# A change to a kernel

A Trainium2 kernel in raw Bass. Each change is traced through the code before it is run; then its result is given, and at the end why.

## The inputs

From the reference program:

~~~python
kernel_name = 'mk_adj_preln_d2_adj_r2_a79ab7'
~~~

The reference program's inputs, by name, type and shape:

~~~text
x: float32 [16, 512, 128]
adj: float32 [512, 512]
L0_gnn_alpha_train: float32 [512]
L0_gnn_w: float32 [128, 128]
L0_gnn_d: float32 [128]
L0_gnn_fc_in_w: float32 [128, 128]
L0_gnn_fc_in_b: float32 [128]
L1_gnn_W: float32 [128, 384]
~~~

## The kernel

This version passes the check below. Parts that the changes do not touch are left out, as marked.

~~~python
from collections import namedtuple
from contextlib import ExitStack
import concourse.bass as bass
from concourse import mybir
F32 = mybir.dt.float32
F32R = mybir.dt.float32r
ALU = mybir.AluOpType
ACT = mybir.ActivationFunctionType
B, N, D = 16, 512, 128
HEADS = 4
HD = D // HEADS
T = N // 128
# ... lines 13 to 19 left out
SCALE = float(HD) ** -0.5
CW = D + 1
CREDIT = 1
WARM_START = 20
LOOP_BATCHES = 2
def wait(eng, sem, value):
    if isinstance(value, int) and value <= 0:
        return
    eng.wait_ge(sem, value)
# ... lines 29 to 32 left out
def settle(eng, waits_met):
    eng.sem_inc(waits_met, 1)
def batch_of(ap, b):
    return ap[b:b + 1] if isinstance(b, int) else ap[bass.ds(b, 1)]
# ... lines 37 to 39 left out
def split3(eng, psum, pairs, first=True, last=True):
    mm = None
    for n, ((lh, ll), (rh, rl)) in enumerate(pairs):
        eng.matmul(psum, lh, rh, start=(first and n == 0), stop=False)
        eng.matmul(psum, lh, rl, start=False, stop=False)
        mm = eng.matmul(psum, ll, rh, start=False, stop=(last and n == len(pairs) - 1))
# ... lines 46 to 86 left out
        self.waits_met = self.norm.waits_met = sem("waits_met")
# ... lines 88 to 95 left out
def first_norm_dve(dve, ln, g, b, part):
    n = GB * g + b
    def src(t):
# ... lines 99 to 124 left out
def setup_block(nc, ctx, x, adj, alpha, w, d, fcw, fcb, wqkv, keep, ln):
    def sb(name, shape, dt=F32):
        return ctx.enter_context(nc.sbuf_tensor(name, shape, dt))
    def sem(name):
        return ctx.enter_context(nc.semaphore(name))
# ... lines 130 to 149 left out
    ps_p = [ctx.enter_context(nc.psum_tensor(f"ps_p{i}", [128, 512], F32)) for i in range(4)]
    ps_c = ctx.enter_context(nc.psum_tensor("ps_c", [128, 3, 512], F32))
    ps_w = ctx.enter_context(nc.psum_tensor("ps_w", [128, 512], F32))
# ... lines 153 to 155 left out
    p_done, ph_done, pl_done = (sem(n) for n in ("p_done", "ph_done", "pl_done"))
# ... lines 157 to 162 left out
    ident = keep["ident"]
# ... lines 164 to 230 left out
    def _(dve):
# ... lines 232 to 243 left out
        for t in range(T):
            dve.wait_ge(adj_in[t], 16)
            dst = p_nat[:, t, :].rearrange("p (u q) -> p u q", u=T)
            src = a_nat[:, t, :].rearrange("p (q u) -> p u q", u=T)
# ... lines 248 to 264 left out
        def low(k, m):
# ... lines 266 to 268 left out
        def step(n):
# ... lines 270 to 274 left out
            for s in range(1, n + 2, 3):
                k = min(3, n + 2 - s)
                last = dve.tensor_tensor(new[:, s:s + k, :],
# ... lines 278 to 299 left out
    def _(pe):
# ... lines 301 to 316 left out
        def power(k, m):
            pe.wait_ge(pow_l, (k - 1) * T + m + 1)
            rows = slice(m * 128, (m + 1) * 128)
            high, low = keep["pH"][k - 1], keep["pL"][k - 1]
# ... lines 321 to 327 left out
            for c in range(T):
                pe.wait_ge(pow_l, (k - 1) * T + c + 1)
                mm = pe.matmul(ps_p[m][:, :], p_h[:, c, rows], low[:, c, :], start=False, stop=(c == T - 1))
            mm.then_inc(pow_mm, 1)
        for n in range(STEPS):
            if n:
                pe.wait_ge(coef_done, n)
            for s in range(1, n + 2, 3):
                k = min(3, n + 2 - s)
                mm = pe.matmul(ps_c[:, (s - 1) // 3, 0:k * CW], q_sb[:, :],
# ... lines 338 to 341 left out
        for j in range(2):
            for m in range(T):
                for part in ("pH", "pL"):
                    mm = pe.matmul(ps_w[0:3, :], pick[:, j, :], keep[part][j][:, m, :],
# ... lines 346 to 362 left out
def ode_stage(nc, ctx, sem, x, adj, x1_dram, qk_dram, v_dram, keep, ln):
    def sb(name, shape, dt=F32):
        return ctx.enter_context(nc.sbuf_tensor(name, shape, dt))
    def bank(name):
        return ctx.enter_context(nc.psum_tensor(name, [128, 512], F32))
# ... lines 368 to 393 left out
    ident = keep["ident"]
    waits_met = ln.waits_met
    ln2n.waits_met = waits_met
# ... lines 397 to 408 left out
        sem(n) for n in ("tail_st", "tail_var", "tail_std", "tail_rs", "tail_sh"))
# ... lines 410 to 415 left out
    BACK_BANKS = [*ps_k, *ps_u]
    NK = len(BACK_BANKS)
# ... lines 418 to 489 left out
    def group(g, steps, prev=True, following=True):
        def back(pair, lo, hi):
# ... lines 492 to 513 left out
    def run(eng, steps):
        group(0, steps, prev=False)
        with eng.Fori(1, NG - 1) as g:
            group(g, steps)
        group(NG - 1, steps, following=False)
        steps.tail()
    def last_group(g):
        return isinstance(g, int) and g == LAST
    def sync(sp):
# ... lines 523 to 530 left out
        def store_x1(g):
            wait(sp, x1_add, T * (g + 1))
            for c in range(GB):
                sp.dma_start(batch_of(x1_dram, GB * g + c).rearrange("o p t d -> p (o t) d"), v[:, 0, :, c, :]).then_inc(x1_out, 16)
        def y_step(g, t):
            if not last_group(g):
                return
            if t == 0:
                wait(sp, ln.u_mm, 3 * B)
                wait(sp, ln.u0l_done, B)
                sp.dma_start(ln.u0[:, :, :, :].rearrange("p b t d -> p b (t d)"),
                             adj.rearrange("(p t) m -> p t m", t=T)).then_inc(keep["adj_in"], 16)
                for s, done in zip((*qk_out, *qk1_out), (16, 16, 32, 32)):
                    wait(sp, s, CREDIT + done * 2 * (LAST - 1))
# ... lines 545 to 548 left out
        def tail():
            def store_qk(b, row, src, done):
                rows = src.shape[1]
                sp.dma_start(batch_of(qk_dram, b)[:, :, row:row + rows, :].rearrange("o p s n -> p (o s) n"),
                             src.bitcast(F32)).then_inc(done, 16)
            wait(sp, x1_add, T * NG)
            for c in range(GB):
                sp.dma_start(batch_of(x1_dram, GB * LAST + c).rearrange("o p t d -> p (o t) d"),
                             v[:, 0, :, c, :]).then_inc(tail_out, 16)
            for item in [*EARLY, *SEQ]:
                if item in REST:
                    kind, c = BACK[item]
                    b = GB * LAST - 2 + c
                    if kind in ("q", "k"):
                        which = 0 if kind == "q" else 1
                        wait(sp, *tail_low(item))
                        if c == 0:
                            store_qk(b, 2 * which, qk[which][:, :, :], qk_out[which])
                        else:
                            for part, src in enumerate((v2_h, v2_l)):
                                store_qk(b, 2 * which + part,
                                         src[:, 2 + which:3 + which, :, :].rearrange("p t b d -> p t (b d)"), qk1_out[which])
                    if kind == "v":
                        wait(sp, *tail_freed(item))
                        src = v_nat[:, :] if c == 0 else x_res[:, :, :].rearrange("p t d -> p (t d)")
                        sp.dma_start(batch_of(v_dram, b).rearrange("o p n -> p (o n)"), src).then_inc(v_out, 16)
                    continue
                kind, c = item
                b = GB * LAST + c
                if kind in ("q", "k"):
                    row = 2 * ("q", "k").index(kind)
                    wait(sp, *tail_low(item))
                    store_qk(b, row, tail_slab(c)[:, row:row + 2, :], tail_out)
                if kind == "v":
                    wait(sp, *tail_freed(item))
                    sp.dma_start(batch_of(v_dram, b).rearrange("o p n -> p (o n)"), tail_v(c)).then_inc(tail_out, 16)
        def back(g, pair, lo, hi):
            for i, (kind, c) in list(enumerate(BACK))[lo:hi]:
                b = 2 * pair + c
                if kind in ("q", "k"):
                    which = 0 if kind == "q" else 1
                    wait(sp, kl_done, len(SPLIT) * (2 * g + pair) + SPLIT.index(i) + 1)
                    if c == 0:
                        dst = batch_of(qk_dram, GB * g + b)[:, :, 2 * which:2 * which + 2, :].rearrange("o p s n -> p (o s) n")
                        sp.dma_start(dst, qk[which][:, :, :].bitcast(F32)).then_inc(qk_out[which], 16)
                    else:
                        for part, src in enumerate(qk_parts(kind, pair, c)):
                            row = 2 * which + part
                            dst = batch_of(qk_dram, GB * g + b)[:, :, row:row + 1, :].rearrange("o p s n -> p (o s n)")
                            sp.dma_start(dst, src.bitcast(F32)).then_inc(qk1_out[which], 16)
                if kind == "v":
                    wait(sp, vn_done, 2 * (2 * g + pair) + c + 1)
                    sp.dma_start(batch_of(v_dram, GB * g + b).rearrange("o p n -> p (o n)"), v_nat[:, :]).then_inc(v_out, 16)
        for s in (*qk_out, *qk1_out, v_out):
            sp.sem_inc(s, CREDIT)
        run(sp, Steps(u=u_step, v=v_step, y=y_step, back=back, tail=tail))
    def gpsimd(pool):
        def v_step(g, b, following):
# ... lines 607 to 613 left out
            pool.tensor_tensor(v[:, 0, :, b, :], v[:, 0, :, b, :], x_res[:, :, :], ALU.add).then_inc(xv_done, 1)
# ... lines 615 to 621 left out
        def tail():
            wait(pool, keep["adj_in"], 16)
            wait(pool, ln.u_mm, 3 * B)
            for t in range(T):
                pool.tensor_scalar(keep["pL"][1][:, t, :].rearrange("p (u q) -> p u q", u=T),
                                   ln.u0[:, t, :, :].rearrange("p t d -> p (t d)").rearrange("p (q u) -> p u q", u=T),
                                   0.0, NEG, ALU.is_equal, ALU.mult).then_inc(keep["mask_done"], 1)
        run(pool, Steps(v=v_step, z=z_step, tail=tail))
    def scalar(act):
        def u_step(g, b, prev):
            for k in range(3):
# ... lines 633 to 635 left out
                act.activation(ut_h[b % 2][:, k, :], u_bank(b, k)[:, :], ACT.Copy).then_inc(uh_done, 1)
# ... lines 637 to 644 left out
        def tail_root(t):
            wait(act, tail_var, t + 1)
            act.activation(std_all[:, GB * t:GB * (t + 1)], mv_all[:, GB * t:GB * (t + 1), 1], ACT.Sqrt,
                           bias=ln2n.eps[:, 0:1]).then_inc(tail_std, 1)
        def tail_relu(t):
            wait(act, tail_sh, t + 1)
            for c in range(GB):
                n = t * GB + c
                act.activation(h2[:, c, t, :], v[:, 0, t, c, :], ACT.Relu, bias=shift_all[:, n:n + 1],
                               scale=std_all[:, n:n + 1]).then_inc(h2_done, 1)
# ... lines 655 to 663 left out
        def tail():
            def high(item):
                if item in EARLY:
                    wait(act, *tail_made(item))
                    kind, c = BACK[item]
                    if c == 0:
                        wait(act, qk_out[0 if kind == "q" else 1], CREDIT + 16 * PR)
                elif item[0] == "t":
# ... lines 672 to 677 left out
                act.activation(tail_out_of(item)[0], tail_bank(item)[:, :], ACT.Copy).then_inc(kh_done, 1)
            def rest_vt(i):
# ... lines 680 to 682 left out
                act.activation(vt[c][:, :], tail_bank(i)[:, :], ACT.Copy).then_inc(vt_done, 1)
            def tail_vt(c):
                wait(act, *tail_made(("vt", c)))
                wait(act, *tail_made(LATE[c] if c < 2 else ("v", c - 2)))
                act.activation(vt[c % 2][:, :], tail_bank(("vt", c))[:, :], ACT.Copy).then_inc(vt_done, 1)
            def rest_v(i):
                wait(act, *tail_made(i))
                if BACK[i][1] == 0:
                    wait(act, v_out, CREDIT + 16 * 2 * PR)
                    act.activation(v_nat[:, :], tail_bank(i)[:, :], ACT.Copy).then_inc(vn_done, 1)
                else:
                    wait(act, xv_done, B)
                    act.activation(x_res[:, :, :].rearrange("p t d -> p (t d)"), tail_bank(i)[:, :], ACT.Copy).then_inc(vn_done, 1)
# ... lines 696 to 713 left out
            act.activation(exp_out[:, :], ln2n.eps[:, 0:1], ACT.Exp).then_inc(exp_ready, 1)
# ... lines 715 to 722 left out
        def v_step(g, b, following):
# ... lines 724 to 732 left out
            for s in qk1_out:
                wait(act, s, CREDIT + 32 * 2 * (g - 1))
            act.activation(v2_h[:, :, b, :], v[:, 2, :, b, :], ACT.Copy).then_inc(v2h_done, 1)
        def z_step(g, t):
            if t == 0 and (not isinstance(g, int) or g != LAST):
                first_norm_act(act, ln, g + 1, GB - 1)
            if t >= 2:
                wait(act, qk1_out[t - 2], CREDIT + 32 * (2 * g - 1))
            wait(act, z_add, T * g + t + 1)
            wait(act, y_mm, T * g)
            act.activation(z_h[:, t, :, :], v[:, 1, t, :, :], ACT.Copy).then_inc(zh_done, 1)
        def back(g, pair, lo, hi):
            pr = 2 * g + pair
            for i, (kind, c) in list(enumerate(BACK))[lo:hi]:
                wait(act, k_mm, NB * pr + i + 1)
                src = BACK_BANKS[i % NK][:, :]
                if kind == "t":
                    if pair:
                        wait(act, k_mm, NB * (pr - 1) + VT[c] + 1)
                    act.activation(ht_h[c][:, :], src, ACT.Copy).then_inc(kh_done, 1)
                elif kind in ("q", "k"):
                    if c == 0:
                        wait(act, qk_out[0 if kind == "q" else 1], CREDIT + 16 * pr)
                    act.activation(qk_parts(kind, pair, c)[0], src, ACT.Copy).then_inc(kh_done, 1)
                elif kind == "vt":
                    if pair:
                        wait(act, k_mm, NB * (pr - 1) + VN[c] + 1)
                    act.activation(vt[c][:, :], src, ACT.Copy).then_inc(vt_done, 1)
                else:
                    wait(act, v_out, CREDIT + 16 * (2 * pr + c))
                    act.activation(v_nat[:, :], src, ACT.Copy).then_inc(vn_done, 1)
        run(act, Steps(u=u_step, v=v_step, back=back, z=z_step, y=y_step, tail=tail))
    def vector(dve):
# ... lines 766 to 792 left out
        def tail_recip(t):
            wait(dve, tail_std, t + 1)
            dve.reciprocal(std_all[:, GB * t:GB * (t + 1)], std_all[:, GB * t:GB * (t + 1)]).then_inc(tail_rs, 1)
            wait(dve, tail_rs, t + 1)
            dve.scalar_tensor_tensor(out=shift_all[:, GB * t:GB * (t + 1)], in0=mv_all[:, GB * t:GB * (t + 1), 0], scalar=-1.0,
                                     in1=std_all[:, GB * t:GB * (t + 1)], op0=ALU.mult, op1=ALU.mult).then_inc(tail_sh, 1)
        def tail():
            def low(item):
                wait(dve, *tail_high(item))
                hi, dst = tail_out_of(item)
                if item not in EARLY and item[0] == "t" and item[1] < 2:
                    wait(dve, *tail_made(VT[item[1]]))
                dve.tensor_tensor(dst, tail_bank(item)[:, :], hi.bitcast(F32), ALU.subtract).then_inc(kl_done, 1)
            def tail_copy_v(c):
                wait(dve, *tail_made(("v", c)))
                dve.tensor_copy(tail_v(c), tail_bank(("v", c))[:, :]).then_inc(tv_done, 1)
            wait(dve, *tail_made(EARLY[2]))
            wait(dve, k_mm, NB * (PR - 1) + VN[0] + 1)
            dve.tensor_copy(vt[0][:, :], tail_bank(EARLY[2])[:, :]).then_inc(rv_done, 1)
            tail_recip(T - 1)
            low(EARLY[0])
            low(EARLY[1])
            low(("t", 0))
            low(EARLY[3])
            low(("t", 1))
            low(EARLY[4])
            low(("q", 0))
            low(("k", 0))
            low(("t", 2))
            low(("q", 1))
            low(("k", 1))
            low(("t", 3))
            tail_copy_v(0)
            low(("q", 2))
            low(("k", 2))
            tail_copy_v(1)
            low(("q", 3))
            low(("k", 3))
            tail_copy_v(2)
            tail_copy_v(3)
        def v_step(g, b, following):
            for t in range(T):
# ... lines 835 to 841 left out
                dve.tensor_tensor(v[:, :, t, b, :], ps_v[t % 2][:, 0:3 * D].rearrange("p (j d) -> p j d", j=3),
                                  keep["g"][:, t, :].rearrange("p (j d) -> p j d", j=3), ALU.add).then_inc(v_add, 1)
# ... lines 844 to 847 left out
        def z_step(g, t):
            wait(dve, z_mm, T * g + t + 1)
            wait(dve, v_add, T * GB * (g + 1))
            dve.tensor_tensor(v[:, 1, t, :, :], ps_z[t % 2][:, :].rearrange("p (b d) -> p b d", b=GB),
                              v[:, 1, t, :, :], ALU.add).then_inc(z_add, 1)
        def y_step(g, t):
            wait(dve, y_mm, T * g + t + 1)
            wait(dve, xv_done, GB * (g + 1))
            dve.tensor_tensor(v[:, 0, t, :, :], ps_z[t % 2][:, :].rearrange("p (b d) -> p b d", b=GB),
                              v[:, 0, t, :, :], ALU.add).then_inc(x1_add, 1)
# ... lines 858 to 861 left out
        def back(g, pair, lo, hi):
            pr = 2 * g + pair
            for i, (kind, c) in list(enumerate(BACK))[lo:hi]:
                if i not in SPLIT:
                    continue
                wait(dve, kh_done, len(SPLIT) * pr + SPLIT.index(i) + 1)
                src = BACK_BANKS[i % NK][:, :]
                if kind == "t":
                    if pair:
                        wait(dve, k_mm, NB * (pr - 1) + VT[c] + 1)
                    dst, high = ht_l[c][:, :], ht_h[c][:, :]
                else:
                    if c == 0:
                        wait(dve, qk_out[0 if kind == "q" else 1], CREDIT + 16 * pr)
                    high, dst = qk_parts(kind, pair, c)
                dve.tensor_tensor(dst, src, high.bitcast(F32), ALU.subtract).then_inc(kl_done, 1)
        run(dve, Steps(u=u_step, v=v_step, back=back, z=z_step, y=y_step, tail=tail))
    def tensor(pe):
        def u_step(g, b, prev):
            nb = GB * g + b
            for k in range(3):
# ... lines 883 to 888 left out
                if k == 0:
                    wait(pe, u0_done, nb + 1)
                    for t in range(T):
                        mm = pe.transpose(ps[:, t * 128:(t + 1) * 128], u0[:, b, t, :], ident[:, :])
                else:
                    wait(pe, u0l_done, nb + 1)
                    mm = split3(pe, ps[:, :], [((u0_h[:, b, m, :], u0_l[:, b, m, :]),
                                                (keep["pH"][k - 1][:, m, :], keep["pL"][k - 1][:, m, :]))
                                               for m in range(T)])
                mm.then_inc(u_mm, 1)
        def v_step(g, b, following):
            nb = GB * g + b
            wait(pe, ul_done, 3 * nb + 3)
            for t in range(T):
                wait(pe, v_add, T * nb + t - 1)
                rows = slice(t * 128, (t + 1) * 128)
                split3(pe, ps_v[t % 2][:, 0:3 * D], [((ut_h[b % 2][:, k, rows], ut_l[b % 2][:, k, rows]),
                                                     (keep["rH"][:, k, :], keep["rL"][:, k, :]))
                                                    for k in range(3)]).then_inc(v_mm, 1)
        def cube(g, t, src_h, src_l, high_done, low_done):
            rows = slice(t * 128, (t + 1) * 128)
            high, low = (keep[part][2] for part in ("pH", "pL"))
            for m in range(T):
                src = src_h[:, m, :, :].rearrange("p b d -> p (b d)")
                if t == 0:
                    high_done(m)
                pe.matmul(ps_z[t % 2][:, :], high[:, m, rows], src, start=(m == 0), stop=False)
                pe.matmul(ps_z[t % 2][:, :], low[:, m, rows], src, start=False, stop=False)
            for m in range(T):
                if t == 0:
                    low_done(m)
                mm = pe.matmul(ps_z[t % 2][:, :], high[:, m, rows], src_l[:, m, :, :].rearrange("p b d -> p (b d)"),
                               start=False, stop=(m == T - 1))
            return mm
# ... lines 923 to 929 left out
        def y_step(g, t):
# ... lines 931 to 936 left out
            if last_group(g) and t == T - 2:
                turn(0)
        def back(g, pair, lo, hi):
            pr = 2 * g + pair
            for i, (kind, c) in list(enumerate(BACK))[lo:hi]:
# ... lines 942 to 944 left out
                elif pair:
                    wait(pe, *freed(max(j for j in range(NB) if j % NK == i), pr - 1))
                if kind == "t":
                    b = 2 * pair + c
                    wait(pe, h2_done, GB * g + b + 1)
                    for t in range(T):
                        mm = pe.transpose(ps[:, t * 128:(t + 1) * 128], h2[:, b, t, :], ident[:, :])
                elif kind == "v":
                    wait(pe, vt_done, 2 * pr + c + 1)
                    for t in range(T):
                        mm = pe.transpose(ps[:, t * 128:(t + 1) * 128], vt[c][:, t * 128:(t + 1) * 128], ident[:, :])
                else:
                    wait(pe, kl_done, len(SPLIT) * pr + c + 1)
                    at = {"q": 0, "k": D, "vt": 2 * D}[kind]
                    mm = split3(pe, ps[:, :], [((keep["wH"][:, at:at + D], keep["wL"][:, at:at + D]),
                                                (ht_h[c][:, :], ht_l[c][:, :]))])
                mm.then_inc(k_mm, 1)
        def turn(t):
            if t == 0:
                for i in (VT[1], SPLIT[-1]):
                    wait(pe, *freed(i, PR - 1))
                wait(pe, v_add, T * B)
            for c in range(GB):
                wait(pe, h2_done, GB * LAST + GB * t + c + 1)
                pe.transpose(HT_BANKS[c][:, t * 128:(t + 1) * 128], h2[:, c, t, :], ident[:, :]).then_inc(tr_mm, 1)
        def tail():
            def make(item, kind, c, high, low):
                ps = tail_bank(item)
                at = {"q": 0, "k": D, "vt": 2 * D}[kind]
                split3(pe, ps[:, :], [((keep["wH"][:, at:at + D], keep["wL"][:, at:at + D]),
                                       (high, low))]).then_inc(k_mm, 1)
            def turn_v(item, src):
                for t in range(T):
                    mm = pe.transpose(tail_bank(item)[:, t * 128:(t + 1) * 128], src[:, t * 128:(t + 1) * 128], ident[:, :])
                mm.then_inc(k_mm, 1)
            def rest(i):
# ... lines 981 to 984 left out
                elif n < 4:
# ... lines 986 to 990 left out
            def seq(item):
                n = SEQ.index(item)
                if n >= len(SEQ_BANKS):
                    wait(pe, *tail_freed(SEQ[n - len(SEQ_BANKS)]))
                else:
                    wait(pe, *tail_freed((EARLY[2], EARLY[3], ("t", 0), ("t", 1), EARLY[4], EARLY[5])[n]))
                if item in LATE:
                    c = BACK[item][1]
                    wait(pe, *tail_freed(VT[c]))
                    turn_v(item, vt[c])
                    return
                kind, c = item
                if kind == "v":
                    wait(pe, *tail_freed(("vt", c)))
                    turn_v(item, vt[c % 2])
                else:
                    wait(pe, *tail_low(("t", c)))
                    make(item, kind, c, *tail_out_of(("t", c)))
            rest(EARLY[0])
            turn(1)
            rest(EARLY[1])
            rest(EARLY[2])
            turn(2)
            rest(EARLY[3])
            rest(EARLY[4])
            rest(EARLY[5])
            turn(3)
            for item in SEQ:
                seq(item)
        run(pe, Steps(u=u_step, v=v_step, back=back, z=z_step, y=y_step, tail=tail))
    return Programs(sync, gpsimd, scalar, vector, tensor)
def load_qk(sp, qk_dram, keep, b, par):
    src = batch_of(qk_dram, b)
    for slot in range(4):
        for st, part in ((keep["q_st"], slot // 2), (keep["k_st"], 2 + slot % 2)):
            sp.dma_start(st[par][HD * slot:HD * (slot + 1), :, :].bitcast(F32),
                         src[:, :, part:part + 1, :].rearrange("o (h e) s n -> e (o s h) n", e=HD)).then_inc(keep["qk_in"][par], 16)
def attention_stage(nc, ctx, sem, x1_dram, qk_dram, v_dram, out, keep):
    def sb(name, shape, dt=F32):
        return ctx.enter_context(nc.sbuf_tensor(name, shape, dt))
    TILES = T * HEADS
# ... lines 1032 to 1047 stand in the diff
    S_BANK = [n % S_BANKS for n in range(TILES - 1)] + [1]
    S_BACK = [next(k for k in range(1, TILES) if S_BANK[n - k] == S_BANK[n]) for n in range(TILES)]
    mask, q_st, k_st = keep["pL"][1][:, :, :].bitcast(F32), keep["q_st"], keep["k_st"]
# ... lines 1051 to 1056 stand in the diff
    o_n = [sb(f"o_n{i}", [128, T * D]) for i in range(2)]
    p_t = [sb(f"p_t{i}", [128, HEADS, T, N]) for i in range(2)]
    ps_s = [ctx.enter_context(nc.psum_tensor(f"ps_s{i}", [128, N], F32)) for i in range(S_BANKS)]
    ps_t = [ctx.enter_context(nc.psum_tensor(f"ps_t{i}", [128, N], F32)) for i in range(T_BANKS)]
    ps_o = ctx.enter_context(nc.psum_tensor("ps_o", [128, N], F32))
    ps_n = ps_o
    ident = keep["ident"]
    waits_met = sem("waits_met2")
    qk_in, mask_done, tail_out = keep["qk_in"], keep["mask_done"], keep["tail_out"]
    TAIL_STORED = 16 * GB * (1 + 2 + 1)
    v_in = [sem(f"v_in{i}") for i in range(2)]
    x_in = [sem(f"x_in{i}") for i in range(2)]
# ... lines 1069 to 1084 stand in the diff
        return t_dve, len(DVE_TILES) * b + DVE_TILES.index(n) + 1
    def tiles_before(n, mine):
        return [(m, COPY_AT[m] // TILES) for m in mine if COPY_AT[m] % TILES == n]
    def copy_tile(eng, m, b, par):
        wait(eng, t_mm, TILES * b + m + 1)
        if m in (ACT_TILES[0], DVE_TILES[0]):
            wait(eng, pv_mm, CREDIT + b - 1)
        it, h = divmod(m, HEADS)
        dst = p_t[par][:, h, :, it * 128:(it + 1) * 128]
        src = ps_t[m % T_BANKS][:, :].rearrange("p (j i) -> p j i", j=T)
        return dst, src
    def sync(sp):
        def load_vx(b, par):
            wait(sp, pv_mm, CREDIT + b - 1)
            sp.dma_start(v_sb[par][:, :, :].rearrange("p t d -> p (t d)"), batch_of(v_dram, b).rearrange("o p n -> p (o n)")).then_inc(v_in[par], 16)
            wait(sp, o_add, CREDIT + b - 1)
            sp.dma_start(x1[par][:, :], batch_of(x1_dram, b).rearrange("o p t d -> p (o t d)")).then_inc(x_in[par], 16)
        def batch(b, par):
            if not (isinstance(b, int) and b in (0, B - 1)):
                wait(sp, s_mm, CREDIT + TILES * b)
                load_qk(sp, qk_dram, keep, b + 1, 1 - par)
            load_vx(b, par)
            if not (isinstance(b, int) and b < 2):
                store(b - 2, par)
        def store(b, par):
            wait(sp, o_add, CREDIT + b + 1)
            sp.dma_start(batch_of(out, b).rearrange("o (p t) d -> p (o t) d", t=T), o_n[par][:, :]).then_inc(o_out[par], 16)
        for s in o_out:
            sp.sem_inc(s, CREDIT)
        for s, value in keep["saved"]:
            wait(sp, s, value)
        batch(0, 0)
        batch(1, 1)
        wait(sp, tail_out, TAIL_STORED)
        with sp.Fori(0, (B - 4) // LOOP_BATCHES) as turn:
            for k in range(LOOP_BATCHES):
# ... lines 1121 to 1195 stand in the diff
            if isinstance(b, int) and b == 0 and n < T_BANKS:
                s, value = keep["bank_free"][S_BANKS + n]
            else:
                s, value = copied(n - T_BANKS, b) if n >= T_BANKS else copied(n - T_BANKS + TILES, b - 1)
            wait(pe, s, value)
            for j in range(T):
# ... lines 1202 to 1225 stand in the diff
                        for m in (ACT_TILES[-1], DVE_TILES[-1]):
                            wait(pe, *copied(m, c))
                        wait(pe, v_in[cp], parity_count(c, cp, 16))
                        wait(pe, o_div, CREDIT + c)
                    cols = slice(HD * hh, HD * (hh + 1))
                    mm = pe.matmul(ps_o[cols, :], v_sb[cp][:, j, cols], p_t[cp][:, hh, j, :],
# ... lines 1232 to 1246 stand in the diff
    qk_dram = nc.dram_tensor("qk_dram", [B, 128, 4, N], F32, kind="Internal").ap()
    v_dram = nc.dram_tensor("v_dram", [B, 128, N], F32, kind="Internal").ap()
    keep = {}
    with ExitStack() as outer:
        keep["ident"] = outer.enter_context(nc.sbuf_tensor("ident", [128, 128], F32))
        keep["pH"] = [outer.enter_context(nc.sbuf_tensor(f"pH{k}", [128, T, N], F32R)) for k in range(3)]
        keep["pL"] = [outer.enter_context(nc.sbuf_tensor(f"pL{k}", [128, T, N], F32R)) for k in range(3)]
        assert HEADS == T
        keep["q_st"], keep["k_st"] = keep["pH"][0::2], keep["pL"][0::2]
        def sem(name):
            return outer.enter_context(nc.semaphore(name))
        for name in ("adj_in", "mask_done", "tail_out"):
            keep[name] = sem("att_" + name)
        keep["qk_in"] = [sem(f"qk_in{i}") for i in range(2)]
        with ExitStack() as kept:
            def sb(name, shape, dt=F32R):
                return kept.enter_context(nc.sbuf_tensor(name, shape, dt))
            keep["rH"], keep["rL"] = sb("rH", [128, 3, 3 * D]), sb("rL", [128, 3, 3 * D])
            keep["wH"], keep["wL"] = sb("wH", [128, 3 * D]), sb("wL", [128, 3 * D])
            keep["g"] = sb("g", [128, T, 3 * D], F32)
            ln = FirstNorm(sb, sem)
            with ExitStack() as ctx:
                setup_block(nc, ctx, x, adj, alpha, w, d, fcw, fcb, wqkv, keep, ln)
            ode_ctx = kept.enter_context(ExitStack())
            ode = ode_stage(nc, ode_ctx, sem, x, adj, x1_dram, qk_dram, v_dram, keep, ln)
        with ExitStack() as ctx:
            attention = attention_stage(nc, ctx, sem, x1_dram, qk_dram, v_dram, out, keep)
            block = ctx.enter_context(nc.Block())
            @block.sync
            def _(sp):
                ode.sync(sp)
                attention.sync(sp)
            @block.gpsimd
            def _(pool):
                ode.gpsimd(pool)
                attention.gpsimd(pool)
            @block.scalar
            def _(act):
                ode.scalar(act)
                attention.scalar(act)
            @block.vector
# ... lines 1288 to 1295 left out
def kernel(**inputs):
# ... lines 1297 to 1305 left out
    args.append(nc.dram_tensor("out_x", (B, N, D), F32, kind="ExternalOutput").ap())
# ... lines 1307 to 1309 left out
~~~

## The check

Each version is built for the chip and then run in the instruction-level simulator with its race detector on. The run must end, and the outputs must be finite and agree with the reference within bounds. A version can fail by a data race, a semaphore race, a deadlock, NaN or inf, wrong values, a read of memory that it has not written, or a refusal by the build. The simulator fills memory that was never written with NaN and refuses most reads of bytes that still belong to an earlier tile.

## Change 1, to the kernel above

~~~diff
--- before.py
+++ after.py
@@ -1032,16 +1032,18 @@
     RING = 8
     LAG = 5
     T_BANKS = 4
-    COPIER = "DDADADADDAAADADA"
+    COPIER = "DDAAADAADDDADADA"
     ACT_TILES = [n for n in range(TILES) if COPIER[n] == "A"]
     DVE_TILES = [n for n in range(TILES) if COPIER[n] == "D"]
-    COPY_AFTER = [2, 1, 1, 1, 0, 2, 0, 3, 2, 1, 1, 1, 2, 0, 2, 0]
+    COPY_AFTER = [3, 3, 0, 0, 0, 2, 0, 3, 1, 1, 1, 0, 2, 0, 2, 0]
     COPY_AT = [n + LAG + after for n, after in enumerate(COPY_AFTER)]
     for mine in (ACT_TILES, DVE_TILES):
         order = [COPY_AT[n] for n in mine]
         assert order == sorted(order) and order[-1] - TILES < order[0]
-    PV_AT = {7: 8, 14: 8}
-    OCOPY_AT, OT_AT, FIN_AT = 14, 15, 15
+    PV_AT = {8: 8, 14: 8}
+    OCOPY_AT, RECIP_AT = 15, 14
+    OT_AT, FIN_AT = 3, 5
+    HALF = N // 2
     assert sum(PV_AT.values()) == HEADS * T and all(n % HEADS == 0 for n in PV_AT.values())
     PV_RANGE = [(sum(PV_AT.get(i, 0) for i in range(n)), sum(PV_AT.get(i, 0) for i in range(n + 1))) for n in range(TILES)]
     S_BANKS = 3
@@ -1051,6 +1053,7 @@
     s_ring = keep["s_ring"]
     low = sb("low", [128, TILES])
     lsum = [sb(f"lsum{i}", [128, TILES]) for i in range(2)]
+    l_rec = sb("l_rec", [128, TILES])
     v_sb = [sb(f"v_sb{i}", [128, T, D]) for i in range(2)]
     x1 = [sb(f"x1_{i}", [128, T * D]) for i in range(2)]
     o_t = sb("o_t", [128, N])
@@ -1069,16 +1072,23 @@
     s_mm, s_max, p_done, t_mm, t_act, t_dve = (sem(n) for n in ("s_mm", "s_max", "p_done", "t_mm", "t_act", "t_dve"))
     pv_mm, o_copy, o_mm, rl_done, o_div, o_add = (sem(n) for n in ("pv_mm", "o_copy", "o_mm", "rl_done", "o_div", "o_add"))
     o_out = [sem(f"o_out{i}") for i in range(2)]
+    last_pv, last_copy, last_turn, last_div, last_add, last_out = (
+        sem(n) for n in ("last_pv", "last_copy", "last_turn", "last_div", "last_add", "last_out"))
+    LAST_B, LAST_PAR = B - 1, (B - 1) % 2
     def run(eng, batch, tail, overlay=False):
         batch(0, 0)
         if overlay:
             for s, value in keep["stored"]:
                 wait(eng, s, value)
-        with eng.Fori(0, (B - 2) // LOOP_BATCHES) as turn:
+        batch(1, 1)
+        with eng.Fori(0, (B - 4) // LOOP_BATCHES) as turn:
             for k in range(LOOP_BATCHES):
-                batch(turn * LOOP_BATCHES + (1 + k), (1 + k) % 2)
-        batch(B - 1, (B - 1) % 2)
-        tail(B, B % 2)
+                batch(turn * LOOP_BATCHES + (2 + k), k % 2)
+        batch(B - 2, 0)
+        batch(B - 1, 1)
+        tail()
+    def started(b, ago):
+        return not (isinstance(b, int) and b < ago)
     def copied(n, b):
         if n in ACT_TILES:
             return t_act, len(ACT_TILES) * b + ACT_TILES.index(n) + 1
@@ -1121,75 +1131,112 @@
                 batch(turn * LOOP_BATCHES + (2 + k), k % 2)
         for b in (B - 2, B - 1):
             batch(b, b % 2)
-        for b in (B - 2, B - 1):
-            store(b, b % 2)
-        for s in o_out:
-            sp.wait_ge(s, CREDIT + 16 * B // 2)
+        store(B - 2, 0)
+        for half in range(2):
+            wait(sp, last_add, half + 1)
+            sp.dma_start(batch_of(out, LAST_B).rearrange("o (p t) d -> p (o t) d", t=T)[:, half * T // 2:(half + 1) * T // 2, :],
+                         o_n[LAST_PAR][:, half * HALF:(half + 1) * HALF].rearrange("p (t d) -> p t d", d=D)).then_inc(last_out, 16)
+        sp.wait_ge(o_out[0], CREDIT + 16 * B // 2)
+        sp.wait_ge(o_out[1], CREDIT + 16 * (B // 2 - 1))
+        sp.wait_ge(last_out, 32)
     def parity_count(b, par, each):
         if isinstance(b, int):
             return each * (b // 2 + 1)
         assert each % 2 == 0
         return b * (each // 2) + (each // 2) * (2 - par)
     def gpsimd(pool):
-        def batch(b, par):
-            if isinstance(b, int) and b == 0:
-                return
-            c, cp = b - 1, 1 - par
+        def add(c, cp):
             wait(pool, o_div, CREDIT + c + 1)
             wait(pool, x_in[cp], parity_count(c, cp, 16))
             pool.tensor_tensor(o_n[cp][:, :], o_n[cp][:, :], x1[cp][:, :], ALU.add).then_inc(o_add, 1)
+        def batch(b, par):
+            if started(b, 2):
+                add(b - 2, par)
+        def tail():
+            add(B - 2, 0)
         pool.sem_inc(o_add, CREDIT)
-        run(pool, batch, batch)
+        run(pool, batch, tail)
     def scalar(act):
-        def batch(b, par, tiles=TILES):
-            first = isinstance(b, int) and b == 0
+        def copy(m, b, par):
+            dst, src = copy_tile(act, m, b, par)
+            act.activation(dst, src, ACT.Copy).then_inc(t_act, 1)
+        def batch(b, par):
             for n in range(TILES):
                 for m, back in tiles_before(n, ACT_TILES):
-                    if (first and back) or not (tiles or back):
-                        continue
-                    dst, src = copy_tile(act, m, b - back, (par + back) % 2)
-                    act.activation(dst, src, ACT.Copy).then_inc(t_act, 1)
-                if n == OCOPY_AT and not first:
+                    if started(b, back):
+                        copy(m, b - back, (par + back) % 2)
+                if n == OCOPY_AT and started(b, 1):
                     wait(act, pv_mm, CREDIT + b)
                     wait(act, o_mm, CREDIT + b - 1)
                     act.activation(o_t[:, :], ps_o[:, :], ACT.Copy).then_inc(o_copy, 1)
-                if tiles:
-                    wait(act, s_max, TILES * b + n + 1)
-                    if n == 0:
-                        wait(act, o_div, CREDIT + b - 1)
-                    act.activation(s_ring[:, n % RING, :], s_ring[:, n % RING, :], ACT.Exp,
-                                   bias=low[:, n:n + 1], scale=-1.0, accum_out=lsum[par][:, n:n + 1]).then_inc(p_done, 1)
+                wait(act, s_max, TILES * b + n + 1)
+                if n == 0:
+                    wait(act, rl_done, b - 1)
+                act.activation(s_ring[:, n % RING, :], s_ring[:, n % RING, :], ACT.Exp,
+                               bias=low[:, n:n + 1], scale=-1.0, accum_out=lsum[par][:, n:n + 1]).then_inc(p_done, 1)
+        def tail():
+            for m in ACT_TILES:
+                if COPY_AT[m] >= TILES:
+                    copy(m, LAST_B, LAST_PAR)
+            wait(act, o_mm, CREDIT + LAST_B)
+            for half in range(2):
+                wait(act, last_pv, half + 1)
+                act.activation(o_t[:, half * HALF:(half + 1) * HALF], ps_s[2 * half][:, 0:HALF], ACT.Copy).then_inc(last_copy, 1)
         act.sem_inc(o_copy, CREDIT)
-        run(act, batch, lambda b, par: batch(b, par, 0), overlay=True)
+        run(act, batch, tail, overlay=True)
     def vector(dve):
         dve.wait_ge(mask_done, T)
-        def batch(b, par, tiles=TILES):
-            first = isinstance(b, int) and b == 0
+        def copy(m, b, par):
+            dst, src = copy_tile(dve, m, b, par)
+            dve.tensor_copy(dst, src).then_inc(t_dve, 1)
+        def recip(c, cp):
+            wait(dve, p_done, TILES * (c + 1))
+            wait(dve, o_div, CREDIT + c)
+            dve.reciprocal(l_rec[:, :], lsum[cp][:, :]).then_inc(rl_done, 1)
+        def finish(c, cp):
+            wait(dve, rl_done, c + 1)
+            wait(dve, o_mm, CREDIT + c + 1)
+            wait(dve, o_out[cp], CREDIT + parity_count(c, cp, 16) - 16)
+            dve.tensor_tensor(o_n[cp][:, :].rearrange("p (a e) -> p a e", e=HD),
+                              ps_n[:, :].rearrange("p (a e) -> p a e", e=HD),
+                              l_rec[:, :].rearrange("p (a o) -> p a o", o=1).to_broadcast([128, TILES, HD]),
+                              ALU.mult).then_inc(o_div, 1)
+        def batch(b, par):
             for n in range(TILES):
                 for m, back in tiles_before(n, DVE_TILES):
-                    if (first and back) or not (tiles or back):
-                        continue
-                    dst, src = copy_tile(dve, m, b - back, (par + back) % 2)
-                    dve.tensor_copy(dst, src).then_inc(t_dve, 1)
-                if tiles:
-                    wait(dve, s_mm, CREDIT + TILES * b + n + 1)
-                    wait(dve, t_mm, TILES * b + n - RING + 1)
-                    settle(dve, waits_met)
-                    dve.tensor_tensor_reduce(s_ring[:, n % RING, :], ps_s[S_BANK[n]][:, :], mask[:, n // HEADS, :],
-                                             -SCALE, 3.0e38, ALU.add, ALU.min, low[:, n:n + 1]).then_inc(s_max, 1)
-                if n == FIN_AT and not first:
-                    c, cp = b - 1, 1 - par
-                    wait(dve, p_done, TILES * b)
-                    dve.reciprocal(lsum[cp][:, :], lsum[cp][:, :]).then_inc(rl_done, 1)
-                    wait(dve, rl_done, b)
-                    wait(dve, o_mm, CREDIT + b)
-                    wait(dve, o_out[cp], CREDIT + parity_count(c, cp, 16) - 16)
-                    dve.tensor_tensor(o_n[cp][:, :].rearrange("p (a e) -> p a e", e=HD),
-                                      ps_n[:, :].rearrange("p (a e) -> p a e", e=HD),
-                                      lsum[cp][:, :].rearrange("p (a o) -> p a o", o=1).to_broadcast([128, TILES, HD]),
-                                      ALU.mult).then_inc(o_div, 1)
+                    if started(b, back):
+                        copy(m, b - back, (par + back) % 2)
+                if n == RECIP_AT and started(b, 1):
+                    recip(b - 1, 1 - par)
+                wait(dve, s_mm, CREDIT + TILES * b + n + 1)
+                wait(dve, t_mm, TILES * b + n - RING + 1)
+                settle(dve, waits_met)
+                dve.tensor_tensor_reduce(s_ring[:, n % RING, :], ps_s[S_BANK[n]][:, :], mask[:, n // HEADS, :],
+                                         -SCALE, 3.0e38, ALU.add, ALU.min, low[:, n:n + 1]).then_inc(s_max, 1)
+                if n == FIN_AT and started(b, 2):
+                    finish(b - 2, par)
+        def tail():
+            late = [m for m in DVE_TILES if COPY_AT[m] >= TILES]
+            for m in late[:-1]:
+                copy(m, LAST_B, LAST_PAR)
+            finish(B - 2, 0)
+            copy(late[-1], LAST_B, LAST_PAR)
+            recip(LAST_B, LAST_PAR)
+            wait(dve, rl_done, B)
+            wait(dve, o_out[LAST_PAR], CREDIT + 16 * (LAST_B // 2))
+            wait(dve, x_in[LAST_PAR], 16 * (LAST_B // 2 + 1))
+            for half in range(2):
+                cols = slice(half * HALF, (half + 1) * HALF)
+                heads = TILES // 2
+                wait(dve, last_turn, half + 1)
+                dve.tensor_tensor(o_n[LAST_PAR][:, cols].rearrange("p (a e) -> p a e", e=HD),
+                                  ps_s[1][:, cols].rearrange("p (a e) -> p a e", e=HD),
+                                  l_rec[:, half * heads:(half + 1) * heads].rearrange("p (a o) -> p a o", o=1).to_broadcast([128, heads, HD]),
+                                  ALU.mult).then_inc(last_div, 1)
+                wait(dve, last_div, half + 1)
+                dve.tensor_tensor(o_n[LAST_PAR][:, cols], o_n[LAST_PAR][:, cols], x1[LAST_PAR][:, cols], ALU.add).then_inc(last_add, 1)
         dve.sem_inc(o_div, CREDIT)
-        run(dve, batch, lambda b, par: batch(b, par, 0), overlay=True)
+        run(dve, batch, tail, overlay=True)
     def tensor(pe):
         def transposes(n, b):
             wait(pe, p_done, TILES * b + n + 1)
@@ -1202,24 +1249,27 @@
                 mm = pe.transpose(ps_t[n % T_BANKS][:, j * 128:(j + 1) * 128],
                                   s_ring[:, n % RING, j * 128:(j + 1) * 128], ident[:, :])
             mm.then_inc(t_mm, 1)
-        def batch(b, par, tiles=TILES):
-            first = isinstance(b, int) and b == 0
+        def turn_out(c):
+            wait(pe, o_copy, CREDIT + c + 1)
+            for t in range(T):
+                mm = pe.transpose(ps_n[:, t * 128:(t + 1) * 128], o_t[:, t * 128:(t + 1) * 128], ident[:, :])
+            mm.then_inc(o_mm, 1)
+        def batch(b, par):
             c, cp = b - 1, 1 - par
             for n in range(TILES):
                 it, h = divmod(n, HEADS)
-                if tiles:
-                    if n == 0:
-                        wait(pe, qk_in[par], parity_count(b, par, 128))
-                    if first and n < S_BANKS:
-                        wait(pe, *keep["bank_free"][n])
-                    wait(pe, s_max, TILES * b + n - S_BACK[n] + 1)
-                    pe.matmul(ps_s[S_BANK[n]][:, :], q_st[par][:, h, it * 128:(it + 1) * 128],
-                              k_st[par][:, h, :], start=True, stop=True).then_inc(s_mm, 1)
-                if n >= LAG and tiles:
+                if n == 0:
+                    wait(pe, qk_in[par], parity_count(b, par, 128))
+                if not started(b, 1) and n < S_BANKS:
+                    wait(pe, *keep["bank_free"][n])
+                wait(pe, s_max, TILES * b + n - S_BACK[n] + 1)
+                pe.matmul(ps_s[S_BANK[n]][:, :], q_st[par][:, h, it * 128:(it + 1) * 128],
+                          k_st[par][:, h, :], start=True, stop=True).then_inc(s_mm, 1)
+                if n >= LAG:
                     transposes(n - LAG, b)
-                if n < LAG and not first:
+                elif started(b, 1):
                     transposes(TILES + n - LAG, c)
-                for k in range(*PV_RANGE[n]) if not first else ():
+                for k in range(*PV_RANGE[n]) if started(b, 1) else ():
                     j, hh = divmod(k, HEADS)
                     if k == 0:
                         wait(pe, *keep["bank_free"][S_BANKS + T_BANKS])
@@ -1232,15 +1282,43 @@
                                    start=(j == 0), stop=(j == T - 1), tile_position=(0, HD * hh))
                     if k == HEADS * T - 1:
                         mm.then_inc(pv_mm, 1)
-                if n == OT_AT and not first:
-                    wait(pe, o_copy, CREDIT + b)
-                    for t in range(T):
-                        mm = pe.transpose(ps_n[:, t * 128:(t + 1) * 128], o_t[:, t * 128:(t + 1) * 128], ident[:, :])
-                    mm.then_inc(o_mm, 1)
+                if n == OT_AT and started(b, 2):
+                    turn_out(b - 2)
+        def last_values(half, lo, hi):
+            rows = slice(half * HALF, (half + 1) * HALF)
+            for j in range(lo, hi):
+                for hh in range(HEADS):
+                    cols = slice(HD * hh, HD * (hh + 1))
+                    mm = pe.matmul(ps_s[2 * half][cols, 0:HALF], v_sb[LAST_PAR][:, j, cols], p_t[LAST_PAR][:, hh, j, rows],
+                                   start=(j == 0), stop=(j == T - 1), tile_position=(0, HD * hh))
+            if hi == T:
+                mm.then_inc(last_pv, 1)
+        def tail():
+            early = TILES // 2 - 1
+            transposes(TILES - LAG, LAST_B)
+            turn_out(B - 2)
+            transposes(TILES - LAG + 1, LAST_B)
+            for mine in (ACT_TILES, DVE_TILES):
+                wait(pe, *copied(max(m for m in mine if m <= early), LAST_B))
+            wait(pe, v_in[LAST_PAR], 16 * (LAST_B // 2 + 1))
+            wait(pe, s_max, TILES * LAST_B + 13)
+            last_values(0, 0, T // 2)
+            for n in range(TILES - LAG + 2, TILES):
+                transposes(n, LAST_B)
+            last_values(0, T // 2, T)
+            for m in (ACT_TILES[-1], DVE_TILES[-1]):
+                wait(pe, *copied(m, LAST_B))
+            wait(pe, s_max, TILES * B)
+            last_values(1, 0, T)
+            for half in range(2):
+                wait(pe, last_copy, half + 1)
+                for t in range(half * T // 2, (half + 1) * T // 2):
+                    mm = pe.transpose(ps_s[1][:, t * 128:(t + 1) * 128], o_t[:, t * 128:(t + 1) * 128], ident[:, :])
+                mm.then_inc(last_turn, 1)
         pe.sem_inc(s_mm, CREDIT)
         pe.sem_inc(pv_mm, CREDIT)
         pe.sem_inc(o_mm, CREDIT)
-        run(pe, batch, lambda b, par: batch(b, par, 0))
+        run(pe, batch, tail)
     return Programs(sync, gpsimd, scalar, vector, tensor)
 def graph_block(nc, x, adj, alpha, w, d, fcw, fcb, wqkv, out):
     x1_dram = nc.dram_tensor("x1_dram", [B, 128, T, D], F32, kind="Internal").ap()
~~~

### Trace

1. The diff, in order.
 - Constants: new `COPIER`, `COPY_AFTER`, `PV_AT` (8 and 14), `OCOPY_AT` 15, `RECIP_AT` 14, `OT_AT` 3, `FIN_AT` 5, `HALF` 256.
 - New SBUF `l_rec` [128,16], 64 bytes per partition.
 - Six semaphores, `last_pv` to `last_out`. `run` peels batches 1 and B-2; its tail takes no arguments. `started` is new.
 - sync: the last store becomes two halves on `last_out`.
 - gpsimd: the add lags two batches.
 - scalar: the `lsum` guard moves to `rl_done`; the tail copies `ps_s[0]` and `ps_s[2]` to `o_t`.
 - vector: `recip` and `finish` are split; the tail finishes batch 15 from `ps_s[1]`.
 - tensor: `turn_out` lags two batches; the tail writes values into `ps_s[0]` and `ps_s[2]`, and transposes into `ps_s[1]`.

2. Copy schedule. ACT_TILES = [2,3,4,6,7,11,13,15] and DVE_TILES = [0,1,5,8,9,10,12,14]. COPY_AT is 8,9,7,8,9,12,11,15,14,15,16,16,19,18,21,20. ACT order is 7,8,9,11,15,16,18,20 and 20-16=4<7. DVE order is 8,9,12,14,15,16,19,21 and 5<8. The asserts hold, and PV_AT sums to 16 in multiples of 4.

3. Can the steady loop lock? Transpose n runs at PE step n+5 and needs copy n-4. Transpose 4 (step 9) needs copy 0 (DVE step 8). Transpose 9 (step 14) needs copy 5 (DVE step 12). Transpose 11 (step 16) needs copy 7 (ACT step 15). Transpose 2 of the next batch (step 23) needs copy 14 (DVE step 21). Each copy needs a transpose from its own step or an earlier one. The score matmul for n=15 uses S_BACK 2 and needs reduce 13; n=0 uses 4 and n=1 uses 2. The DVE reduce at n needs transpose n-8, from PE step n-3. No cycle appears.

4. The shared `ps_o`/`ps_n` bank over batches. In batch b, `turn_out(b-2)` at step 3 waits `o_copy` >= CREDIT+b-1, which the ACT copy at step 15 of batch b-1 gives. `finish(b-2)` at DVE step 5 waits `o_mm` CREDIT+b-1. The value matmuls of b-1 at PE step 8 wait `o_div` CREDIT+b-1, which that finish meets. The ACT copy at step 15 waits `pv_mm` CREDIT+b, reached at PE step 14, and `o_mm` CREDIT+b-1, so `o_t` is free. For b=1 these are met by the credits. The rotation closes.

5. `l_rec` and `lsum`. `recip(c)` waits `p_done` 16(c+1) and `o_div` CREDIT+c, so the previous finish has read `l_rec`. `finish(c)` waits `rl_done` c+1, which also orders the same-engine read after write. ACT at n=0 of batch b waits `rl_done` b-1, so recip(b-2) has read `lsum[par]`. At b=0 and 1 the helper skips values <= 0, and nothing earlier uses the buffer.

6. Loads and stores. `load_vx(b)` waits `o_add` CREDIT+b-1, so add(b-2) has read `x1[par]`. That add runs after finish in batch b, and no wait of batch b needs this load. Parity counts: `o_out[1]` gets stores 1..13, seven, matching CREDIT+16*7; `o_out[0]` gets eight. `x_in[1]` and `v_in[1]` reach 128, as the tail asks. The half stores read [128,2,128] into columns 0:2 and 2:4. These agree.

7. Tail order, batch 15. PE: transpose 11, `turn_out(14)`, transpose 12, then waits on copies 7 (ACT) and 5 (DVE). Rows 0:256 of `p_t` are tiles 0..7, all covered by these. `s_max` 253 means reduce 12, the last user of bank 0, is done. Transposes 13, 14 and 15 need copies 9, 10 and 11; DVE copies 10 and 12 before `finish(14)`, whose `o_mm` comes from the earlier `turn_out(14)`. ACT copies 11, 13, 15. The tail does not deadlock.

8. Tail values. `last_values` writes quadrant 32hh of `ps_s[0]` or `ps_s[2]` with start at j=0; each quadrant has its own group, and the interleaved transposes into `ps_t` write other banks, so they do not disturb the bits. Half 1 waits copies 15 and 14 and `s_max` 256, so banks 1 and 2 are free. ACT reads `ps_s[0]` while PE may write `ps_s[2]`: separate banks.

9. The final transposes. Both halves write one bank: `pe.transpose(ps_s[1][:, t * 128:(t + 1) * 128], ...)`, t=0,1 and then t=2,3. DVE, after `wait(dve, last_turn, half + 1)`, reads `ps_s[1][:, cols]`. For half 0 it reads columns 0:256 once `last_turn` is 1. Is PE's write of columns 256:512 ordered after that read? Before half 1, PE executes only `wait(pe, last_copy, half + 1)`, value 2. `last_copy` is raised by ACT after copying `ps_s[2]`, which depends on `last_pv` 2 and on nothing from DVE. `last_div` and `last_add` are never awaited by PE.

10. Do they overlap in time? `last_values(1, 0, T)` precedes the half 0 transposes on PE, so `last_pv` 2 is raised about when they start. ACT copies its second half during them; `last_copy` 2 arrives close to `last_turn` 1. PE then writes t=2,3 while DVE is in its 256-column multiply. Both cover all 128 partitions, hence every quadrant of that bank. The Trainium skill's PSUM page states that a TensorE write and a VectorE read on one bank and quadrant collide even at disjoint columns, with no arbitration.

11. Can disjoint columns excuse it? Byte ranges 0..1023 and 1024..2047 of the one 2 KiB bank do not overlap, but by that page the guard must be per bank and quadrant. Nothing printed provides one, so the suspicion stands.

12. Remaining places. The half 0 add reads only SBUF and waits `last_div`; `o_n[1]` waits for store 13 through `o_out[1]` 113. Operands are legal: DVE multiply takes one PSUM input, and Pool stays in SBUF. Small growth of 64 bytes shifts later buffers over left-out ones; the guards for that are not printed.

13. Weighing. Step 9's unordered pair is the only fault found, and step 10 makes overlap likely on the ordinary schedule. Deadlock, counts and values closed. The forecast is a PSUM bank conflict in `ps_s[1]` between PE's second-half transposes and DVE's first-half read, with some chance that the check ignores disjoint columns.

Verdict before the run: it fails with a data race (chance of passing: 24 in 100).

### Result

The version failed with a data race.

~~~text
PsumBankConflict: PSUM bank conflict (core 0): PE WRITE(ps_s1) and the earlier DVE READ(ps_s1) both use PSUM bank 1, partitions 0-31, and nothing orders them: the earlier instruction is DVE instruction #1332 and engine PE is only synchronized with DVE instructions through #1330.
Prior Instruction I-4142 : DVE TensorTensor wait:S[last_turn]>=1 out=[dt.float32@o_n1_set:[[512, 128], [1, 256]]] in=[dt.float32@ps_s1_set:[[512, 128], [1, 256]], dt.float32@l_rec_set:[[16, 128], [1, 8], [0, 32]]] op=AluOpType.mult  update:S[last_div]++1
Current Instruction I-6967 :  PE Matmult wait:S[last_copy]>=2 out=[dt.float32@ps_s1_set+256:[[512, 128], [1, 128]]] in=[dt.float32@ident_set:[[128, 128], [1, 128]], dt.float32@o_t_set+256:[[512, 128], [1, 128]]] start_tensor_calc=True stop_tensor_calc=True is_transpose=True tile_size=(128, 128) tile_position=(0, 0) 
~~~

## Trying a fix

Step 9 found this fault. The message's DVE TensorTensor #1332 is its half 0 multiply, updating `last_div`; PE's I-6967, at `ps_s1_set+256`, is the first half 1 transpose. PE waited only for `last_copy` 2, leaving it synchronized with DVE through #1330.

~~~diff
--- before.py
+++ after.py
@@ -1313,4 +1313,5 @@
             for half in range(2):
                 wait(pe, last_copy, half + 1)
+                wait(pe, last_div, half)
                 for t in range(half * T // 2, (half + 1) * T // 2):
                     mm = pe.transpose(ps_s[1][:, t * 128:(t + 1) * 128], o_t[:, t * 128:(t + 1) * 128], ident[:, :])
~~~

For half 0 the helper skips value 0; for half 1 PE waits for `last_div` 1, raised after the first multiply has read `ps_s[1]`. That multiply needs only `last_turn` 1, already issued, so no cycle forms. The second `last_div` increment follows `last_turn` 2 and therefore this wait, so the count cannot race. No memory is added. The remaining risk is a later fault that this conflict hid, which the traced tail does not show. Chance of passing: 91 in 100.

The patched version passed the check.

The pass confirms that the new wait closes the reported conflict; the patched version was not run on a chip. It cures the fault but gives up the overlap of PE's second-half transposes with DVE's first multiply. Turning and reading half 1 in `ps_s[0]` instead, free by `last_copy` 1, could keep it; that is untested. The forecast's "needs only `last_turn` 1" is false: DVE first also waits for `rl_done`, `o_out[LAST_PAR]` and `x_in[LAST_PAR]`, none raised by PE's second half.

## Why change 1 failed

The deciding rule, stated by the Trainium skill's PSUM page and applied by the check, keeps two engines apart by bank and quadrant, so disjoint columns do not help. Before the change, PE turned all of `o_t` ahead of one `o_mm` increment, DVE read the bank after it, and the next value matmuls into that bank waited for `o_div`, so no write fell beside the read. By the page, a chip would be harmed wherever the accesses overlap: `PSUM_COLLISION`, with wrong data in the read; not run there.

The trace in hindsight. The forecast was right, for the right cause. Step 9 decided it by asking what orders PE's second-half transposes after DVE's first-half multiply; steps 10 and 11 applied the bank rule. Step 9's "on nothing from DVE" is too broad: `last_pv` 2 follows PE's wait for DVE's copy of tile 14, and the reciprocal and the multiply after it are left unordered. Step 4 is too broad as well: for b=1 the credits meet the waits on `o_mm` and `o_div`, but `pv_mm` CREDIT+1 needs the value matmuls of PE step 14. Step 10's timing is an estimate, and the report needs only the missing order. The result settles the doubt in step 13: the check does object to disjoint columns in one bank. Step 12 left the memory shifted by `l_rec` open because its guards are in left-out lines; the patched version keeps `l_rec` and passes, so the check found no fault there.

To carry over. When a result is split into pieces that share one PSUM bank, check that the producer's next write waits for the consumer's read of the piece before it, since disjoint columns do not separate two engines within a bank and quadrant.
